# A change to a kernel

A Trainium2 kernel in raw Bass. Each change is traced through the code before it is run; then its result is given, and at the end why.

## The inputs

From the reference program:

~~~python
kernel_name = 'mk_perceiver_d2_seqx_r4_1e10bf'
~~~

The reference program's inputs, by name, type and shape:

~~~text
x: float32 [8, 64, 256]
ctx_1024: float32 [8, 1601, 256]
L0_xattn_Wq: float32 [256, 256]
L0_xattn_Wk: float32 [256, 256]
L0_xattn_Wv: float32 [256, 256]
L0_xattn_Wo: float32 [256, 256]
L0_attn_Wq: float32 [256, 256]
L0_attn_Wk: float32 [256, 256]
L0_attn_Wv: float32 [256, 256]
L0_attn_Wo: float32 [256, 256]
L0_attn_bo: float32 [256]
L0_ffn_Wg: float32 [256, 256]
L0_ffn_bg: float32 [256]
L0_ffn_We: float32 [8, 256, 256]
L0_ffn_be: float32 [8, 256]
L1_xattn_Wq: float32 [256, 256]
L1_xattn_bq: float32 [256]
L1_xattn_Wk: float32 [256, 256]
L1_xattn_bk: float32 [256]
L1_xattn_Wv: float32 [256, 256]
L1_xattn_bv: float32 [256]
L1_xattn_Wo: float32 [256, 256]
L1_xattn_bo: float32 [256]
L1_attn_A: float32 [64, 64]
L1_attn_B: float32 [64, 256]
L1_attn_C: float32 [256, 64]
L1_attn_gamma: float32 [256]
L1_attn_beta: float32 [256]
L1_ffn_router_gate: float32 [8, 256]
L1_ffn_w_gate: float32 [8, 1024, 256]
L1_ffn_router_up: float32 [8, 256]
L1_ffn_w_up: float32 [8, 1024, 256]
L1_ffn_router_down: float32 [8, 1024]
L1_ffn_w_down: float32 [8, 256, 1024]
~~~

## The kernel

This version passes the check below. Parts that the changes do not touch are left out, as marked.

~~~python
from contextlib import ExitStack
import concourse.bass as bass
import numpy as np
from concourse import mybir
F32 = mybir.dt.float32
F16 = mybir.dt.float16
U32 = mybir.dt.uint32
ALU = mybir.AluOpType
ACT = mybir.ActivationFunctionType
AX = mybir.AxisListType
P = 128
D = 256
KC = D // P
B = 8
NQ = 64
T = B * NQ
TT = T // P
H = 16
DH = D // H
NP = H // 2
S = 1601
KT = -(-S // P)
HALF = (S + 1) // 2
E = 8
FI = 1024
IT = FI // P
# ... lines 27 to 33 stand in the diff
F32_MAX = 3.4028234663852886e38
CLAMP = 1e6
HALVES = [(0, HALF), (HALF, S - HALF)]
TILE_ROWS = [min(P, S - P * k) for k in range(KT)]
QUARTERS = [(0, HALF - HALF // 2), (HALF - HALF // 2, HALF // 2), (HALF, HALF // 2), (HALF + HALF // 2, HALF // 2)]
# ... lines 39 to 45 stand in the diff
              1: ["S", "P1", "V3", "P2", "W"],
              2: ["S", "V4", "P3", "W"],
              3: ["S", "V5", "P4", "W"],
              4: ["S", "O", "K4", "P5", "W"],
              5: ["V6", "S", "K5", "P6", "W"],
              6: ["S", "P7", "K6", "P8", "W"],
              7: ["S", "K7", "P9", "W"],
              8: ["S", "V0", "P10", "W"],
              9: ["S", "V1", "P11", "W"],
              10: ["S", "N0", "P12", "W"],
              11: ["S", "P13", "N1", "P14", "W"],
              12: ["S", "P15", "N2", "W", "T", "N3"]}
# ... lines 58 to 68 stand in the diff
    return 3 if kind == "prologue" and name[0] == "P" and int(name[1:]) % 2 else 2
def pair_and_half(i):
# ... lines 71 to 77 stand in the diff
        s = (at - back) % (2 * KT)
        if buffer(s // KT, s % KT) == buffer(u, k):
            return back
    raise AssertionError
def has_unit(kind, name):
    if name in ("S", "W") or name in OWN_UNITS:
        return True
    if name == "O":
        return kind != "first"
    if name[0] == "N":
        return kind in ("first", "inner")
    return kind != "last"
def batches_ahead(kind, name):
    if kind in ("prologue", "end"):
        return 1 if name[0] == "N" else 0
    return 0 if name in OWN_UNITS else {"O": -1, "N": 2}.get(name[0], 1)
def build(nc, d, out):
    with ExitStack() as ctx:
        def sb(stack, name, shape, dt=F32):
            return stack.enter_context(nc.sbuf_tensor(name, shape, dt))
        sems = {}
        def sem(name):
            if name not in sems:
                sems[name] = ctx.enter_context(nc.semaphore(name))
            return sems[name]
        def need(eng, name, value):
            if isinstance(value, int) and value <= 0:
# ... lines 105 to 123 stand in the diff
        lnb = {}
        def ln_buffers(stack, tag):
            lnb[tag] = dict(
                xn=sb(stack, f"xn_{tag}", [P, TT, D]), xnT=sb(stack, f"xnT_{tag}", [P, KC, T]),
                h=sb(stack, f"xh_{tag}", [P, KC, T], F16), l=sb(stack, f"xl_{tag}", [P, KC, T], F16),
                st=sb(stack, f"st_{tag}", [P, TT, 6]), mv=sb(stack, f"mv_{tag}", [P, TT, 2]),
                ve=sb(stack, f"ve_{tag}", [P, TT]), rstd=sb(stack, f"rs_{tag}", [P, TT]))
        with ExitStack() as s:
            ln_buffers(s, "moe")
            xch = [sb(s, f"xch{r}", [P, E, KC, T], F16) for r in range(2)]
# ... lines 134 to 156 left out
        with ExitStack() as s:
# ... lines 158 to 166 left out
            a_wT = sb(s, "a_wT", [P, KC, T])
# ... lines 168 to 177 left out
            fbh = sb(s, "fbh", [1, E * D], F16)
            fbl = sb(s, "fbl", [1, E * D], F16)
            ones16 = sb(s, "ones16", [1, P], F16)
# ... lines 181 to 183 left out
            f_s = sb(s, "f_s", [P, 3, TT])
            f_t = sb(s, "f_t", [P, TT, 8])
            f_i = sb(s, "f_i", [P, TT, 8], U32)
# ... lines 187 to 193 stand in the diff
            cT = sb(s, "cT", [N, D])
            st_s = sb(s, "st_s", [N, B, NQ])
            g_a = sb(s, "g_a", [P, TT, D])
            g_n = sb(s, "g_n", [P, TT, D])
# ... lines 198 to 226 stand in the diff
        def units(kind):
            if kind == "prologue":
                return [n for n in PROLOGUE_UNITS if n != "Q"]
            if kind == "end":
                return ["O"]
            return [n for k in range(KT) for n in STEP_UNITS[k] if n not in ("S", "W") and has_unit(kind, n)]
        def last_use(kind, g, name):
            def signal(kind_, g_, n):
                sem_name, per = READ_BY[n[0]]
                return sem_name, per * (g_ + batches_ahead(kind_, n)) + int(n[1:] or 0) + 1
# ... lines 237 to 257 left out
        def _(sp):
            def load(dst, src, name):
                sp.dma_start(dst, src).then_inc(sem(name), 16)
# ... lines 261 to 264 left out
            def restack(g, u, mts=(0, 1)):
                for mt in mts:
                    sp.wait_ge(sem("klo_done"), K_UNITS * g + 4 * mt + 4)
# ... lines 268 to 278 left out
            def load_parts(g, b, u):
                for h in range(2):
                    need(sp, f"parts_in{h}", 32 * (g - B))
                for h, (k0, w) in enumerate(HALVES):
                    sp.wait_ge(sem("v_mm"), V_UNITS * (g - 2) + (4 if h == 0 else V_UNITS))
                    for part, c in enumerate((ch, cl)):
                        load(c[u][:, :, k0:k0 + w], d["cparts"][b, part, :, :, k0:k0 + w], f"parts_in{h}")
            load(x[:, :, :], d["x"], "x_in")
            for layer in range(2):
                if layer == 0:
                    load(wkv32[:, :, :, :], d["wkv"][0], "wkv0_in")
                    load_ctx(0, 0)
                    load_ctx(1, 1)
# ... lines 292 to 304 stand in the diff
                             d["qscratch"][part][:, mt, :].rearrange("(j r) c -> r j c", j=4), "qs_in")
                restack(g0, 0, (1,))
                if layer == 0:
# ... lines 308 to 310 left out
                def body(b, u):
                    g = g0 + b
                    ahead = isinstance(b, int) and b >= B - 3
                    lastb = isinstance(b, int) and b == B - 1
# ... lines 315 to 329 left out
                if layer == 0:
# ... lines 331 to 335 left out
                    sp.wait_ge(sem("scratch_out"), 16 * B)
# ... lines 337 to 339 left out
            for h in range(2):
                sp.wait_ge(sem(f"parts_in{h}"), 32 * B)
# ... lines 342 to 355 left out
        def _(pool):
            def load(dst, src, name):
                pool.dma_start(dst, src).then_inc(sem(name), 16)
# ... lines 359 to 362 left out
                nc.gpsimd.tensor_tensor(lnb[tag]["rstd"][:, :], lnb[tag]["ve"][:, :], half[:, :], ALU.pow)\
                  .then_inc(sem("rstd_ready"), 1)
            nc.gpsimd.memset(half[:, :], -0.5).then_inc(sem("half_ready"), 1)
# ... lines 366 to 377 stand in the diff
                        pool.wait_ge(sem("khi_done"), K_UNITS * g + ku + 1)
                        need(pool, "klo_done", K_UNITS * g + ku)
                        nc.gpsimd.tensor_tensor(kl[:, mt, k0:k0 + w], k32[:, ku % 4, 0:w], kh[:, mt, k0:k0 + w],
                                                ALU.subtract).then_inc(sem("klo_done"), 1)
                klo(g0, range(8))
                klo(g0 + 1, range(4))
# ... lines 384 to 395 stand in the diff
            inverse_root("mid")
            cross(0)
            pool.wait_ge(sem("x_cross"), 1)
            pool.wait_ge(sem("mid_free"), 1)
            load(aw[:, :, :, :], d["aw"], "aw_in")
            load(fw32[:, :, :], d["fw"], "fw_in")
            load(fb32[:, :], d["fb"], "fw_in")
            load(wg[:, :, :], d["wg"], "wg_in")
            nc.gpsimd.memset(ones16[:, :], 1.0).then_inc(sem("ones16"), 1)
            load(wq[:, :, :], d["wq"][1], "wq_in")
# ... lines 406 to 417 left out
            for it in range(IT):
                pool.wait_ge(sem("ihi_done"), it + 1)
                nc.gpsimd.tensor_tensor(il[:, it, :], i32[:, it % 2, :], ih[:, it, :],
                                        ALU.subtract).then_inc(sem("ilo_done"), 1)
        @block.tensor
        def _(pe):
            def mm(o, lhsT, rhs, start, stop, shared=False):
                return nc.tensor.matmul(o, lhsT, rhs, start=start, stop=stop, skip_group_check=shared)
# ... lines 426 to 430 left out
            def input_ready(layer, g, h):
                if layer == 0:
                    pe.wait_ge(sem("clo_done"), 4 * g + 2 * h + 2)
                else:
                    for h_ in range(h + 1):
                        pe.wait_ge(sem(f"parts_in{h_}"), 32 * (g - B + 1))
# ... lines 437 to 444 left out
            def v_unit(layer, g, u, vu, o):
# ... lines 446 to 452 left out
                last.then_inc(sem("v_mm"), 1)
            def p_unit(g, i, o):
                j, h = pair_and_half(i)
                k0, w = HALVES[h]
                r, mt = slice(32 * (j % 4), 32 * (j % 4) + 32), j // 4
                if i == 0:
                    pe.wait_ge(sem("qbcur_ready"), g + 1)
                pe.wait_ge(sem("khi_done"), K_UNITS * g + 4 * mt + 2 * h + 2)
                for a0, a1 in ((0, BANK), (BANK, w)):
                    last = mm(o[:, a0:a1], qbcur[r, mt, :], kh[r, mt, k0 + a0:k0 + a1], True, True)
                last.then_inc(sem("p_mm"), 1)
            def t_unit(g, o):
                pe.wait_ge(sem("m_ready"), g + 1)
                for j in range(NP):
# ... lines 467 to 475 stand in the diff
                ahead = batches_ahead(kind, name)
                gu, uu = g + ahead, (u, 1 - u)[ahead % 2]
                if letter in "KN":
                    k_unit(layer, gu, uu, i, o)
                elif letter == "V":
                    v_unit(layer, gu, uu, i, o)
                elif letter == "P":
                    p_unit(gu, i, o)
                elif letter == "T":
                    t_unit(gu, o)
                else:
                    o_unit(gu, o)
            def scores(g, u, k):
                n = TILE_ROWS[k]
                if k == 0:
                    pe.wait_ge(sem("qcur_ready"), g + 1)
                    pe.wait_ge(sem("row_done"), g + 1)
                    for mt in range(2):
                        pe.wait_ge(sem(f"stacked{mt}"), 16 * 12 * (g + 1))
                for hb in range(2):
# ... lines 496 to 515 stand in the diff
                pe.wait_ge(sem("kvw_ready"), layer + 1)
                for name in PROLOGUE_UNITS:
                    if name == "Q":
                        transposes(3 * layer, "mid", 6)
                        pe.wait_ge(sem("wq_in"), 16 * (layer + 1))
                        q_projection(layer)
# ... lines 522 to 527 stand in the diff
                        for name in STEP_UNITS[k]:
                            if not has_unit(kind, name):
                                continue
                            if name == "S":
                                scores(g, u, k)
                            elif name == "W" and k >= LAG:
                                weigh(g, u, k - LAG)
                            elif name == "W":
                                if kind != "first":
                                    weigh(g - 1, 1 - u, KT + k - LAG)
# ... lines 538 to 544 left out
            def transposes(m, tag, bank=4):
                for t in range(TT):
                    pe.wait_ge(sem("xn_ready"), TT * m + t + 1)
                    for kc in range(KC):
                        last = nc.tensor.transpose(ps[:, bank + kc, P * t:P * t + P], lnb[tag]["xn"][:, t, P * kc:P * kc + P],
                                                   ident[:, :])
                last.then_inc(sem("xnT_mm"), 1)
                pe.wait_ge(sem("xnT_ready"), m + 1)
            def q_projection(layer):
                for mt in range(2):
                    for kc in range(KC):
                        last = mm(ps[:, mt, :], wq[:, kc, P * mt:P * mt + P], lnb["mid"]["xnT"][:, kc, :],
                                  kc == 0, kc == KC - 1)
                last.then_inc(sem("q_mm"), 1)
            def out_projection(layer):
# ... lines 560 to 571 stand in the diff
            xnT = lnb["mid"]["xnT"]
            pe.wait_ge(sem("aw_in"), 16)
            pe.wait_ge(sem("x_cross"), 1)
            for t in range(TT):
                for kc in range(KC):
                    last = mm(ps[:, 6 + t // 2, D * (t % 2):D * (t % 2) + D], xnT[:, kc, P * t:P * t + P],
# ... lines 578 to 598 left out
            pe.wait_ge(sem("a_wT"), 1)
# ... lines 600 to 647 left out
            for k in range(6):
# ... lines 649 to 654 left out
                if k < 5:
                    mm(ps[0:N, 0, 0:N], am[:, k, 1, :], am[:, k, 0, :], True, True)
                    mm(ps[0:N, 1, 0:N], am[:, k, 0, :], am[:, k, 1, :], True, True).then_inc(sem("am_mm"), 1)
# ... lines 658 to 726 left out
        def _(act):
# ... lines 728 to 740 left out
            def split_ctx(g, u, i):
                h, kc = i // 2, i % 2
                k0, w = HALVES[h]
# ... lines 744 to 746 left out
                nc.scalar.activation(ch[u][:, kc, k0:k0 + w], c32[:, h, kc, 0:w], ACT.Copy).then_inc(sem("chi_done"), 1)
            def after_unit(layer, kind, g, b, u, name):
                letter, i = name[0], int(name[1:] or 0)
                o = slot[place(name, kind)]
                ahead = batches_ahead(kind, name)
                gu = g + ahead
                if letter in "KN":
                    mt, (k0, w) = i // 4, QUARTERS[i % 4]
                    act.wait_ge(sem("k_mm"), K_UNITS * gu + i + 1)
                    need(act, "klo_done", K_UNITS * gu + i - 3)
                    need(act, f"stacked{mt}", 16 * 12 * gu)
                    how = dict(scale=1 / W_SCALE)
                    func = ACT.Copy
                    if layer:
# ... lines 761 to 774 stand in the diff
                    need(act, "main_mm", 2 * KT * (gu - 1))
# ... lines 776 to 794 stand in the diff
                                         ACT.Exp, scale=DH ** -0.5).then_inc(sem("exp_done"), 1)
            def cross(layer):
                g0 = B * layer
# ... lines 798 to 800 left out
                for name in PROLOGUE_UNITS:
                    if name == "Q":
# ... lines 803 to 807 left out
                        for mt in range(2):
                            if layer:
                                ins = nc.scalar.activation(q32[:, mt, :], ps[:, mt, :], ACT.Identity,
                                                           bias=bias[:, 0, mt:mt + 1])
# ... lines 812 to 829 left out
            act.dma_start(ident[:, :], d["ident"]).then_inc(sem("ident_in"), 16)
# ... lines 831 to 834 left out
            for t in range(2):
                act.wait_ge(sem("a_qk_mm"), t + 1)
                nc.scalar.activation(a_q[:, t, :, :, :], heads_by_dim(ps[:, t, 0:D]), ACT.Copy)
                nc.scalar.activation(a_k[:, t, :], ps[:, t, D:2 * D], ACT.Copy).then_inc(sem("a_qk"), 1)
            act.wait_ge(sem("fw_in"), 32)
            nc.scalar.activation(fwh[:, :, :], fw32[:, :, :], ACT.Copy, scale=W_SCALE)
            nc.scalar.activation(fbh[:, :], fb32[:, :], ACT.Copy, scale=W_SCALE).then_inc(sem("fwh_ready"), 1)
            act.wait_ge(sem("a_max"), 1)
            for t in range(TT):
                ins = nc.scalar.activation(a_e[:, t, :], ps[:, 4, H * t:H * t + H], ACT.Exp, scale=DH ** -0.5,
                                           bias=a_s[:, 1, t:t + 1], accum_out=a_s[:, 2, t:t + 1])
            ins.then_inc(sem("a_exp"), 1)
            act.wait_ge(sem("a_wT_mm"), 1)
            nc.scalar.activation(a_wT[:, :, :], ps[:, 6:8, :], ACT.Copy).then_inc(sem("a_wT"), 1)
# ... lines 849 to 858 left out
            for i in range(TT * E // 2):
                act.wait_ge(sem("f_mm"), i + 1)
                for n in range(2):
# ... lines 862 to 865 left out
                    nc.scalar.activation(f_y[:, q % 4, :], ps[:, 4 + i % 4, D * n:D * n + D], ACT.Relu,
                                         scale=f_w[:, i // 4, e:e + 1]).then_inc(sem("f_r"), 1)
# ... lines 868 to 874 stand in the diff
            nc.scalar.activation(st_s[:, :, :], ps[0:N, 2, :].rearrange("n (b q) -> n b q", b=B), ACT.Copy)\
               .then_inc(sem("scan"), 1)
            for k in range(1, 6):
                act.wait_ge(sem("am_mm"), k)
                nc.scalar.activation(am[:, k, :, :], ps[0:N, 0:2, 0:N], ACT.Copy).then_inc(sem("am_pow"), 1)
# ... lines 880 to 884 left out
            for h in range(2):
                act.wait_ge(sem(f"parts_in{h}"), 32 * B)
# ... lines 887 to 901 left out
            def inner(it):
# ... lines 903 to 907 left out
                nc.scalar.activation(ih[:, it, :], i32[:, it % 2, :], ACT.Copy).then_inc(sem("ihi_done"), 1)
# ... lines 909 to 911 left out
            def scale_tokens(i):
                r, e = i // E, i % E
                for t in range(TT):
                    ins = nc.scalar.activation(xc[:, 1, t, :], lnb["moe"]["xn"][:, t, :], ACT.Copy,
                                               scale=cmb[:, TT * r + t, e:e + 1])
# ... lines 917 to 935 left out
            nc.scalar.activation(ldT[:, :], ps[0:E, 4, :], ACT.Copy).then_inc(sem("ldT_ready"), 1)
# ... lines 937 to 941 left out
        def _(dve):
            chained, powers = [0], [0]
            def link(ins):
                chained[0] += 1
                ins.then_inc(sem("dve_chain"), 1)
                dve.wait_ge(sem("dve_chain"), chained[0])
# ... lines 948 to 968 left out
            def split_kv(layer):
                dve.wait_ge(sem("kvh_ready"), layer + 1)
                for n, (hi, lo) in enumerate(((wkh, wkl), (wvh, wvl))):
                    ins = nc.vector.scalar_tensor_tensor(lo[layer][:, :, :], wkv32[:, :, n, :], W_SCALE,
                                                         hi[layer][:, :, :], ALU.mult, ALU.subtract)
                ins.then_inc(sem("kvw_ready"), 1)
            def split_ctx(g, u, i):
                h, kc = i // 2, i % 2
                k0, w = HALVES[h]
# ... lines 978 to 1001 stand in the diff
                    dve.wait_ge(sem("p_mm"), 2 * NP * gu + i + 1)
                    if i == 0:
                        need(dve, "m32_done", gu)
                    nc.vector.reduce_max(mpart[:, j, h:h + 1], o[:, 0:w], AX.X).then_inc(sem("max_done"), 1)
                elif letter == "T":
                    max_ready(gu)
            def max_ready(g):
                dve.wait_ge(sem("max_done"), 2 * NP * (g + 1))
                need(dve, "m_ready", g)
                nc.vector.tensor_tensor(m32[:, :].unsqueeze(2), mpart[:, :, 0:1], mpart[:, :, 1:2], ALU.max)\
                   .then_inc(sem("m32_done"), 1)
                dve.wait_ge(sem("m32_done"), g + 1)
                need(dve, "t_mm", g)
                nc.vector.tensor_scalar(m16[:, :], m32[:, :], 1 / M_SCALE, None, ALU.mult).then_inc(sem("m_ready"), 1)
            def take_high_queries(g, b):
                need(dve, "p_mm", 2 * NP * g)
                nc.vector.tensor_copy(qbcur[:, :, :].rearrange("p m (h q) -> p m h q", h=2), qbh[:, :, b, :, :])\
                  .then_inc(sem("qbcur_ready"), 1)
# ... lines 1020 to 1044 stand in the diff
                    for i in range(4):
                        split_ctx(0, 0, i)
                dve.wait_ge(sem("v_ones"), layer + 1)
                for name in PROLOGUE_UNITS:
                    if name == "Q":
                        dve.wait_ge(sem("q32_done"), 2 * (layer + 1))
                        link(nc.vector.tensor_copy(qh[:, :, :], q32[:, :, :]))
                        link(nc.vector.tensor_tensor(ql[:, :, :], q32[:, :, :], qh[:, :, :], ALU.subtract))
                        for dst, src in ((qbh, qh), (qbl, ql)):
                            for side in range(2):
                                ins = nc.vector.tensor_scalar(dst[:, :, :, side, :],
                                                              src[:, :, :].rearrange("p m (b q) -> p m b q", b=B),
                                                              small[:, SM_EVEN + side:SM_EVEN + side + 1], None, ALU.mult)
                        ins.then_inc(sem("qb_ready"), 1)
                        dve.wait_ge(sem("qb_ready"), layer + 1)
                        take_high_queries(g0, 0)
                        continue
# ... lines 1062 to 1072 stand in the diff
                        if k == 0 and kind != "last":
# ... lines 1074 to 1097 stand in the diff
                link(nc.vector.tensor_tensor(x[:, :, :], x[:, :, :], o, ALU.add))
                if layer:
                    link(nc.vector.tensor_tensor(x[:, :, :], x[:, :, :],
                                                 rows[:, 2:3, :].broadcast_to([P, TT, D]), ALU.add))
                nc.vector.nop().then_inc(sem("x_cross"), 1)
            dve.wait_ge(sem("x_in"), 16)
            norm_x("mid")
# ... lines 1105 to 1113 stand in the diff
            nc.vector.tensor_copy(a_v[:, :, :], ps[:, 6:8, :].rearrange("p b (t c) -> p (b t) c", t=2))\
              .then_inc(sem("a_v"), 1)
            for t in range(2, TT):
# ... lines 1117 to 1120 left out
            nc.vector.scalar_tensor_tensor(fwl[:, :, :], fw32[:, :, :], W_SCALE, fwh[:, :, :], ALU.mult,
                                           ALU.subtract).then_inc(sem("fw_ready"), 1)
            nc.vector.scalar_tensor_tensor(fbl[:, :], fb32[:, :], W_SCALE, fbh[:, :], ALU.mult,
                                           ALU.subtract).then_inc(sem("fw_ready"), 1)
# ... lines 1125 to 1156 left out
            nc.vector.tensor_scalar(f_s[:, 0, :], f_s[:, 2, :], -1.0, None, ALU.mult).then_inc(sem("f_m"), 1)
# ... lines 1158 to 1173 left out
            for q in range(TT * E):
                t = q // E
                dve.wait_ge(sem("f_r"), q + 1)
                need(dve, "f_add", q)
                nc.vector.tensor_tensor(x[:, t, :], x[:, t, :], f_y[:, q % 4, :], ALU.add).then_inc(sem("f_add"), 1)
            dve.wait_ge(sem("f_add"), TT * E)
            split_kv(1)
            nc.vector.nop().then_inc(sem("mid_done"), 1)
            norm_x("mid")
# ... lines 1183 to 1189 stand in the diff
                dve.wait_ge(sem("scan_mm"), k + 1)
                nc.vector.tensor_tensor(st_s[:, :, back:NQ], st_s[:, :, back:NQ],
                                        ps[0:N, 3, 0:B * (NQ - back)].rearrange("n (b q) -> n b q", b=B),
                                        ALU.add).then_inc(sem("scan"), 1)
# ... lines 1194 to 1198 left out
            link(nc.vector.tensor_tensor(g_a[:, :, :], g_n[:, :, :], rows[:, 3:4, :].broadcast_to([P, TT, D]), ALU.mult))
# ... lines 1200 to 1208 left out
            for h in range(2):
                dve.wait_ge(sem(f"parts_in{h}"), 32 * B)
# ... lines 1211 to 1213 left out
            def split_w(w):
                dve.wait_ge(sem("whi_done"), w + 1)
                nc.vector.scalar_tensor_tensor(wl[:, w % 2, :], w32[:, w % 3, :], W_SCALE, wh[:, w % 2, :],
                                               ALU.mult, ALU.subtract).then_inc(sem("wlo_done"), 1)
# ... lines 1218 to 1254 left out
            for i in range(2 * E):
                dve.wait_ge(sem("xch_ready"), i + 1)
                b_ = 4 + 2 * (i % 2)
                nc.vector.tensor_tensor(xcl[i // E][:, i % E, :, :], ps[:, b_:b_ + 2, :], xch[i // E][:, i % E, :, :],
                                        ALU.subtract).then_inc(sem("xcl_ready"), 1)
# ... lines 1260 to 1263 left out
            for it in range(IT):
# ... lines 1265 to 1275 left out
                nc.vector.scalar_tensor_tensor(i32[:, it % 2, :], u_ps, 1 / (W_SCALE * W_SCALE), sg[:, 1, :],
                                               ALU.mult, ALU.mult).then_inc(sem("inter"), 1)
# ... lines 1278 to 1286 left out
            for e in range(E):
# ... lines 1288 to 1291 left out
                for t in range(TT):
                    o = ps[:, 2 * (e % 2) + t // 2, D * (t % 2):D * (t % 2) + D]
                    ins = nc.vector.scalar_tensor_tensor(x[:, t, :], o, cmb2[:, 2 * TT + t, e:e + 1], x[:, t, :],
                                                         ALU.mult, ALU.add)
# ... lines 1296 to 1298 left out
def lay_out(a):
    def chunks(w):
        return w.reshape(-1, P, w.shape[1]).transpose(1, 0, 2)
    d = {}
    d["x"] = a["x"].reshape(TT, P, D).transpose(1, 0, 2)
# ... lines 1304 to 1316 stand in the diff
    d["am"] = np.stack([a["L1_attn_A"], a["L1_attn_A"].T], 1)
    d["bT"] = chunks(a["L1_attn_B"].T)
    d["cT"] = a["L1_attn_C"].T
    d["rw"] = np.stack([chunks(a["L1_ffn_router_gate"].T), chunks(a["L1_ffn_router_up"].T)], 2)
    d["rdw"] = chunks(a["L1_ffn_router_down"].T)
    gu = np.stack([a["L1_ffn_w_gate"], a["L1_ffn_w_up"]])
    d["wgu"] = gu.reshape(2, E, IT, P, KC, P).transpose(2, 0, 5, 4, 1, 3).reshape(2 * IT, P, KC * E * P)
    d["wd"] = a["L1_ffn_w_down"].reshape(E, D, IT, P).transpose(0, 3, 2, 1).reshape(E, P, IT * D)
    d["ident"] = np.eye(P, dtype=np.float32)
# ... lines 1326 to 1335 left out
def kernel(**inputs):
# ... lines 1337 to 1344 left out
    d["qscratch"] = nc.dram_tensor("qscratch", (2, P, 2, 2 * T), mybir.dt.float16, kind="Internal").ap()
# ... lines 1346 to 1349 left out
~~~

## The check

Each version is built for the chip and then run in the instruction-level simulator with its race detector on. The run must end, and the outputs must be finite and agree with the reference within bounds. A version can fail by a data race, a semaphore race, a deadlock, NaN or inf, wrong values, a read of memory that it has not written, or a refusal by the build. The simulator fills memory that was never written with NaN and refuses most reads of bytes that still belong to an earlier tile.

## Change 1, to the kernel above

~~~diff
--- before.py
+++ after.py
@@ -27,7 +27,8 @@
 N = 64
 BANK = 512
 STACK = 96
-VW = 65
+VW = DH + 1
+GROUPS = H // 4
 W_SCALE = 256.0
 M_SCALE = 64.0
 LN_EPS = 1e-5
@@ -39,7 +40,6 @@
 QW = QUARTERS[0][1]
 V_TILES = [range(2 * v, min(2 * v + 2, KT)) for v in range((KT + 1) // 2)]
 K_UNITS, V_UNITS = 8, len(V_TILES)
-PRING = 4
 PROLOGUE_UNITS = ("K0 K1 K2 K3 Q K4 K5 K6 P0 P1 K7 P2 P3 V0 P4 P5 V1 P6 P7 P8 P9 P10 P11 P12 P13 P14 P15 T "
                   "N0 N1 N2 N3").split()
 STEP_UNITS = {0: ["V2", "P0", "S", "W"],
@@ -58,11 +58,9 @@
 OWN_UNITS = ("V2", "V3", "V4", "V5", "V6")
 CTX_STEPS = {4: 0, 6: 1, 8: 2, 10: 3}
 LAG = 3
-READ_BY = {"K": ("khi_done", K_UNITS), "N": ("khi_done", K_UNITS), "V": ("vlo_done", V_UNITS),
+PRING = 5
+READ_BY = {"K": ("khi_done", K_UNITS), "N": ("khi_done", K_UNITS), "V": ("v_done", V_UNITS),
            "P": ("max_done", 2 * NP), "T": ("row_done", 1), "O": ("oT_done", 1)}
-def prob_buffer(u, k):
-    step = KT * u + k
-    return step % PRING if step < 20 else (step - 20) % 3
 def place(name, kind):
     if name[0] in "KNV":
         return int(name[1:]) % 2
@@ -71,7 +69,7 @@
     return (i // 2, i % 2) if i < NP else (NP // 2 + i % (NP // 2), (i - NP) // (NP // 2))
 def exp_buffer(u, k):
     step = KT * u + k
-    return step % 3 if step < 24 else step - 24
+    return step % 4 if step < 16 else (step - 16) % PRING
 def steps_back(buffer, u, k):
     at = KT * u + k
     for back in range(1, 2 * KT):
@@ -105,19 +103,20 @@
                 return
             eng.wait_ge(sem(name), value)
         x = sb(ctx, "x", [P, TT, D])
-        oT = sb(ctx, "oT", [P, 2, T])
+        oT = sb(ctx, "oT", [P, GROUPS, T])
         wkv32 = sb(ctx, "wkv32", [P, KC, 2, D])
         wkh = [sb(ctx, f"wkh{i}", [P, KC, D], F16) for i in range(2)]
         wkl = [sb(ctx, f"wkl{i}", [P, KC, D], F16) for i in range(2)]
         wvh = [sb(ctx, f"wvh{i}", [P, KC, D], F16) for i in range(2)]
         wvl = [sb(ctx, f"wvl{i}", [P, KC, D], F16) for i in range(2)]
         wq = sb(ctx, "wq", [P, KC, D])
-        wo = sb(ctx, "wo", [P, 2, D])
+        wo = sb(ctx, "wo", [P, GROUPS, D])
         ident = sb(ctx, "ident", [P, P])
         ident16 = sb(ctx, "ident16", [P, P], F16)
         small = sb(ctx, "small", [P, 24])
-        bias = sb(ctx, "bias", [P, 3, 2])
-        rows = sb(ctx, "rows", [P, 5, D])
+        bias = sb(ctx, "bias", [P, 2, 2])
+        rows = sb(ctx, "rows", [P, 6, D])
+        sel = sb(ctx, "sel", [P, P])
         am = sb(ctx, "am", [N, 6, 2, N])
         half = sb(ctx, "half", [P, TT])
         SM_EVEN, SM_IOTA, SM_MIX = 0, 2, 10
@@ -187,7 +186,7 @@
             f_m = sb(s, "f_m", [P, TT, 1], U32)
             f_f = sb(s, "f_f", [P, TT])
             f_w = sb(s, "f_w", [P, TT, E])
-            f_y = sb(s, "f_y", [P, 4, D])
+            f_y = a_wT[:, :, :].rearrange("p k (a c) -> p (k a) c", c=D)
         with ExitStack() as s:
             ln_buffers(s, "ssm")
             bT = sb(s, "bT", [P, KC, N])
@@ -198,29 +197,26 @@
             g_m = sb(s, "g_m", [P, TT, D])
             g_z = sb(s, "g_z", [P, TT, D])
             g_f = sb(s, "g_f", [P, TT, D], U32)
-        p32 = sb(ctx, "p32", [P, 3, H * NQ])
-        ph = sb(ctx, "ph", [P, PRING, H * NQ], F16)
-        pl = sb(ctx, "pl", [P, PRING, H * NQ], F16)
+        p32 = sb(ctx, "p32", [P, PRING, H * NQ])
         qs = sb(ctx, "qs", [STACK, NP, B, P], F16)
         qbh = sb(ctx, "qbh", [P, 2, B, 2, NQ], F16)
-        qbl = ph[:, 0:2, :].rearrange("p m (b h q) -> p m b h q", b=B, h=2)
         qbcur = sb(ctx, "qbcur", [P, 2, P], F16)
         qcur = [sb(ctx, f"qcur{i}", [STACK + 1, NP, P], F16) for i in range(2)]
-        ks = [sb(ctx, f"ks{i}", [STACK + 1, NP, S], F16) for i in range(2)]
+        ks = [sb(ctx, f"ks{i}", [P, NP, S], F16) for i in range(2)]
+        qbl = ks[1][:, 0:2, 0:2 * T].rearrange("p m (b h q) -> p m b h q", b=B, h=2)
         k32 = sb(ctx, "k32", [P, 4, QW])
         kh = sb(ctx, "kh", [P, 2, S], F16)
         kl = sb(ctx, "kl", [P, 2, S], F16)
-        v = sb(ctx, "v", [P, KT, NP, VW], F16)
+        v = sb(ctx, "v", [P, KT, H, VW])
         mpart = sb(ctx, "mpart", [P, NP, 2])
         m32 = sb(ctx, "m32", [P, NP])
         m16 = sb(ctx, "m16", [P, NP], F16)
-        rinv = sb(ctx, "rinv", [P, 2, 4])
-        osum = sb(ctx, "osum", [P, 2, 4, DH])
-        opart = sb(ctx, "opart", [P, 2, 4, DH])
+        rinv = sb(ctx, "rinv", [P, GROUPS, NQ])
+        osum = sb(ctx, "osum", [P, GROUPS, NQ])
         ps = ctx.enter_context(nc.psum_tensor("ps", [P, 8, BANK], F32))
         flat = ps[:, :, :].rearrange("p b c -> p (b c)")
         slot = [flat[:, 2048:2560], flat[:, 2560:3072], flat[:, 3072:4096], flat[:, 1024:2048]]
-        pvb = ps[:, 2:4, 0:4 * VW].rearrange("p b (j c) -> p b j c", c=VW)
+        pvb = ps[:, 2, 0:GROUPS * NQ].rearrange("p (g q) -> p g q", g=GROUPS)
         block = ctx.enter_context(nc.Block())
         def kind_of(b):
             return {0: "first", B - 2: "next_to_last", B - 1: "last"}.get(b, "inner") if isinstance(b, int) else "inner"
@@ -292,13 +288,13 @@
                 else:
                     sp.wait_ge(sem("mid_done"), 3)
                 g0 = B * layer
-                for u in range(2):
-                    load(ks[u][STACK:STACK + 1, :, :], d["ones"], "ones_in")
+                load(ks[0][STACK:STACK + 1, :, :], d["ones"], "ones_in")
                 restack(g0, 0, (0,))
                 sp.wait_ge(sem("qb_ready"), layer + 1)
                 load(d["qscratch"][0], qbh[:, :, :, :, :].rearrange("p m b h q -> p m (b h q)"), "q_out")
-                load(d["qscratch"][1], qbl.rearrange("p m b h q -> p m (b h q)"), "q_out")
+                load(d["qscratch"][1], ks[1][:, 0:2, 0:2 * T], "q_out")
                 sp.wait_ge(sem("q_out"), 32 * (layer + 1))
+                load(ks[1][STACK:STACK + 1, :, :], d["ones"], "ones_in")
                 for row, part in ((0, 0), (32, 0), (64, 1)):
                     for mt in range(2):
                         load(qs[row:row + 32, 4 * mt:4 * mt + 4, :, :].rearrange("r j b q -> r j (b q)"),
@@ -366,12 +362,13 @@
             load(small[:, :], d["small"], "const_in")
             load(bias[:, :, :], d["bias"], "const_in")
             load(rows[:, :, :], d["rows"], "const_in")
+            load(sel[:, :], d["sel"], "const_in")
             load(am[:, 0, :, :], d["am"], "am_in")
             load(wq[:, :, :], d["wq"][0], "wq_in")
             load(wo[:, :, :], d["wo"][0], "wo_in")
             def cross(layer):
                 g0 = B * layer
-                nc.gpsimd.memset(v[:, :, :, 32:33], 1.0).then_inc(sem("v_ones"), 1)
+                nc.gpsimd.memset(v[:, :, :, DH:VW], 1.0).then_inc(sem("v_ones"), 1)
                 def klo(g, units):
                     for ku in units:
                         mt, (k0, w) = ku // 4, QUARTERS[ku % 4]
@@ -384,12 +381,8 @@
                 def body(b, u):
                     g = g0 + b
                     for k in range(KT):
-                        n, buf = TILE_ROWS[k], prob_buffer(u, k)
-                        pool.wait_ge(sem("phi_done"), KT * g + k + 1)
-                        nc.gpsimd.tensor_tensor(pl[0:n, buf, :], p32[0:n, exp_buffer(u, k), :], ph[0:n, buf, :],
-                                                ALU.subtract).then_inc(sem("plo_done"), 1)
                         for name in STEP_UNITS[k]:
-                            if name[0] in "KN"[layer:] and has_unit(kind_of(b), name):
+                            if name[0] in "KN" and has_unit(kind_of(b), name):
                                 klo(g + batches_ahead("inner", name), [int(name[1])])
                 each_batch(pool, layer, body)
             pool.wait_ge(sem("half_ready"), 1)
@@ -467,9 +460,9 @@
                     last = mm(o[0:1, P * j:P * j + P], m16[:, j:j + 1], ident16[:, :], True, True)
                 last.then_inc(sem("t_mm"), 1)
             def o_unit(g, o):
-                pe.wait_ge(sem("o_norm"), g + 1)
-                nc.tensor.transpose(o[:, 0:P], osum[:, :, :, :].rearrange("p b j d -> p (b j d)"),
-                                    ident[:, :]).then_inc(sem("o_mm"), 1)
+                pe.wait_ge(sem("o_copied"), g + 1)
+                mm(o[:, 0:GROUPS * NQ], sel[:, :], osum[:, :, :].rearrange("p g q -> p (g q)"), True,
+                   True).then_inc(sem("o_mm"), 1)
             def run_unit(layer, kind, g, u, name):
                 letter, i = name[0], int(name[1:] or 0)
                 o = use_slot(kind, g, name)
@@ -496,20 +489,21 @@
                     need(pe, "exp_done", 2 * KT * g + 2 * k - 1 + hb)
                     for jj in range(4):
                         j = 4 * hb + jj
-                        last = mm(ps[0:n, hb, P * jj:P * jj + P], ks[u][:, j, P * k:P * k + n], qcur[u][:, j, :],
+                        last = mm(ps[0:n, hb, P * jj:P * jj + P], ks[u][0:STACK + 1, j, P * k:P * k + n], qcur[u][:, j, :],
                                   True, True)
                     last.then_inc(sem("main_mm"), 1)
             def weigh(g, u, k):
-                n, buf = TILE_ROWS[k], prob_buffer(u, k)
+                n, buf = TILE_ROWS[k], exp_buffer(u, k)
                 if k == 0:
-                    need(pe, "o_norm", g)
+                    need(pe, "o_copied", g)
                 if k % 2 == 0:
-                    pe.wait_ge(sem("vlo_done"), V_UNITS * g + k // 2 + 1)
-                pe.wait_ge(sem("plo_done"), KT * g + k + 1)
-                for j in range(NP):
-                    o = pvb[:, j // 4, j % 4, :]
-                    mm(o[:, :], ph[0:n, buf, P * j:P * j + P], v[0:n, k, j, :], k == 0 and j % 4 == 0, k == KT - 1, True)
-                    last = mm(o[:, 0:33], pl[0:n, buf, P * j:P * j + P], v[0:n, k, j, 0:33], False, k == KT - 1, True)
+                    pe.wait_ge(sem("v_done"), V_UNITS * g + k // 2 + 1)
+                pe.wait_ge(sem("exp_done"), 2 * KT * g + 2 * k + 2)
+                for gr in range(GROUPS):
+                    for c in range(4):
+                        h = 4 * gr + c
+                        last = mm(pvb[32 * c:32 * c + VW, gr, :], v[0:n, k, h, :], p32[0:n, buf, NQ * h:NQ * h + NQ],
+                                  k == 0 and gr == 0, k == KT - 1, True)
                 last.then_inc(sem("pv_mm"), 1)
             def cross(layer):
                 g0 = B * layer
@@ -522,6 +516,7 @@
                         continue
                     run_unit(layer, "prologue", g0, 0, name)
                 pe.wait_ge(sem("ones_in"), 32 * (layer + 1))
+                pe.wait_ge(sem("pv_clear"), layer + 1)
                 def body(b, u):
                     g, kind = g0 + b, kind_of(b)
                     for k in range(KT):
@@ -560,12 +555,13 @@
                 pe.wait_ge(sem("oT_done"), B * (layer + 1))
                 pe.wait_ge(sem("wo_in"), 16 * (layer + 1))
                 for t in range(TT):
-                    for e in range(2):
+                    for e in range(GROUPS):
                         last = mm(ps[:, t // 2, D * (t % 2):D * (t % 2) + D], oT[:, e, P * t:P * t + P], wo[:, e, :],
-                                  e == 0, e == 1)
+                                  e == 0, e == GROUPS - 1)
                 last.then_inc(sem("xo_mm"), 1)
             pe.wait_ge(sem("ident_in"), 16)
             pe.wait_ge(sem("const_ready"), 1)
+            pe.wait_ge(sem("const_in"), 64)
             cross(0)
             out_projection(0)
             transposes(1, "mid")
@@ -761,14 +757,14 @@
                         func, how["bias"] = ACT.Identity, bias[:, 1, mt:mt + 1]
                     nc.scalar.activation(k32[:, i % 4, 0:w], o[:, 0:w], func, **how).then_inc(sem("k32_done"), 1)
                     nc.scalar.activation(kh[:, mt, k0:k0 + w], o[:, 0:w], func, **how).then_inc(sem("khi_done"), 1)
-                elif letter == "V":
+                elif letter == "V" and layer == 0:
                     kts = V_TILES[i]
                     n = TILE_ROWS[kts[0]]
                     act.wait_ge(sem("v_mm"), V_UNITS * gu + i + 1)
                     need(act, "pv_mm", KT * (gu - 1) + kts[-1] + 1)
-                    nc.scalar.activation(v[0:n, kts[0]:kts[-1] + 1, :, 0:32],
-                                         o[0:n, 0:D * len(kts)].rearrange("p (k j c) -> p k j c", j=NP, c=32),
-                                         ACT.Copy, scale=1 / W_SCALE).then_inc(sem("vhi_done"), 1)
+                    nc.scalar.activation(v[0:n, kts[0]:kts[-1] + 1, :, 0:DH],
+                                         o[0:n, 0:D * len(kts)].rearrange("p (k h d) -> p k h d", h=H, d=DH),
+                                         ACT.Copy, scale=1 / W_SCALE).then_inc(sem("v_done"), 1)
                 elif letter == "T":
                     uu = (u, 1 - u)[ahead]
                     act.wait_ge(sem("t_mm"), gu + 1)
@@ -776,19 +772,9 @@
                     nc.scalar.activation(qcur[uu][STACK:STACK + 1, :, :],
                                          o[0:1, :].rearrange("p (j q) -> p j q", j=NP), ACT.Copy, scale=-1.0)\
                        .then_inc(sem("row_done"), 1)
-                elif letter == "O":
-                    bo = b + ahead
-                    act.wait_ge(sem("o_mm"), gu + 1)
-                    for e in range(2):
-                        dst, src = oT[:, e, bass.ds(NQ * bo, NQ)], o[:, NQ * e:NQ * e + NQ]
-                        if layer:
-                            ins = nc.scalar.activation(dst, src, ACT.Identity, bias=bias[:, 2, e:e + 1])
-                        else:
-                            ins = nc.scalar.activation(dst, src, ACT.Copy)
-                    ins.then_inc(sem("oT_done"), 1)
             def exps(g, u, k):
                 n = TILE_ROWS[k]
-                need(act, "plo_done", KT * g + k - steps_back(exp_buffer, u, k) + 1)
+                need(act, "pv_mm", KT * g + k - steps_back(exp_buffer, u, k) + 1)
                 for hb in range(2):
                     act.wait_ge(sem("main_mm"), 2 * KT * g + 2 * k + hb + 1)
                     nc.scalar.activation(p32[0:n, exp_buffer(u, k), BANK * hb:BANK * hb + BANK], ps[0:n, hb, :],
@@ -868,7 +854,7 @@
             split_kv(1)
             nc.scalar.nop().then_inc(sem("mid_done"), 1)
             act.wait_ge(sem("mid_done"), 3)
-            act.wait_ge(sem("const_in"), 48)
+            act.wait_ge(sem("const_in"), 64)
             cross(1)
             copy_T(4, "ssm")
             act.wait_ge(sem("u_mm"), 1)
@@ -978,24 +964,27 @@
                 dve.wait_ge(sem("chi_done"), 4 * g + i + 1)
                 nc.vector.tensor_tensor(cl[u][:, kc, k0:k0 + w], c32[:, h, kc, 0:w], ch[u][:, kc, k0:k0 + w],
                                         ALU.subtract).then_inc(sem("clo_done"), 1)
-            def after_unit(kind, g, name):
+            def after_unit(layer, kind, g, b, name):
                 letter, i = name[0], int(name[1:] or 0)
                 o = slot[place(name, kind)]
-                gu = g + batches_ahead(kind, name)
+                ahead = batches_ahead(kind, name)
+                gu = g + ahead
                 if letter == "V":
                     kts = V_TILES[i]
                     n = TILE_ROWS[kts[0]]
-                    dve.wait_ge(sem("vhi_done"), V_UNITS * gu + i + 1)
+                    dve.wait_ge(sem("v_mm"), V_UNITS * gu + i + 1)
+                    need(dve, "pv_mm", KT * (gu - 1) + kts[-1] + 1)
                     nc.vector.scalar_tensor_tensor(
-                        v[0:n, kts[0]:kts[-1] + 1, :, 33:65],
-                        o[0:n, 0:D * len(kts)].rearrange("p (k j c) -> p k j c", j=NP, c=32), 1 / W_SCALE,
-                        v[0:n, kts[0]:kts[-1] + 1, :, 0:32], ALU.mult, ALU.subtract).then_inc(sem("vlo_done"), 1)
-                elif letter == "K":
-                    mt, (k0, w) = i // 4, QUARTERS[i % 4]
-                    dve.wait_ge(sem("khi_done"), K_UNITS * gu + i + 1)
-                    dve.wait_ge(sem("klo_done"), K_UNITS * gu + i)
-                    nc.vector.tensor_tensor(kl[:, mt, k0:k0 + w], k32[:, i % 4, 0:w], kh[:, mt, k0:k0 + w],
-                                            ALU.subtract).then_inc(sem("klo_done"), 1)
+                        v[0:n, kts[0]:kts[-1] + 1, :, 0:DH],
+                        o[0:n, 0:D * len(kts)].rearrange("p (k h d) -> p k h d", h=H, d=DH), 1 / W_SCALE,
+                        rows[0:n, 5, :].rearrange("p (h d) -> p h d", h=H).unsqueeze(1)
+                        .broadcast_to([n, len(kts), H, DH]), ALU.mult, ALU.add).then_inc(sem("v_done"), 1)
+                elif letter == "O":
+                    bo = b + ahead
+                    dve.wait_ge(sem("o_mm"), gu + 1)
+                    link(nc.vector.reciprocal(rinv[:, :, :], o[:, 0:GROUPS * NQ].rearrange("p (g q) -> p g q", g=GROUPS)))
+                    nc.vector.tensor_tensor(oT[:, :, bass.ds(NQ * bo, NQ)], osum[:, :, :], rinv[:, :, :], ALU.mult)\
+                      .then_inc(sem("oT_done"), 1)
                 elif letter == "P":
                     j, h = pair_and_half(i)
                     w = HALVES[h][1]
@@ -1020,25 +1009,9 @@
             def take_queries(g, b, u):
                 need(dve, "main_mm", 2 * KT * (g - 1))
                 nc.vector.tensor_copy(qcur[u][0:STACK, :, :], qs[:, :, b, :]).then_inc(sem("qcur_ready"), 1)
-            def normalise(g):
+            def take_sums(g):
                 dve.wait_ge(sem("pv_mm"), KT * (g + 1))
-                nc.vector.reciprocal(rinv[:, :, :].unsqueeze(3), pvb[:, :, :, 32:33])
-                for r, c in ((slice(0, 64), 0), (slice(64, 128), DH)):
-                    ins = nc.vector.tensor_copy(osum[r, :, :, :], pvb[r, :, :, c:c + DH])
-                ins.then_inc(sem("o_step"), 1)
-                dve.wait_ge(sem("o_step"), 2 * g + 1)
-                for r, c in ((slice(0, 64), 33), (slice(64, 128), 33 + DH)):
-                    ins = nc.vector.tensor_tensor(opart[r, :, :, :], osum[r, :, :, :], pvb[r, :, :, c:c + DH], ALU.add)
-                ins.then_inc(sem("o_step"), 1)
-                dve.wait_ge(sem("o_step"), 2 * g + 2)
-                nc.vector.tensor_tensor(osum[:, :, :, :], opart[:, :, :, :],
-                                        rinv[:, :, :].unsqueeze(3).broadcast_to([P, 2, 4, DH]), ALU.mult)\
-                   .then_inc(sem("o_norm"), 1)
-            def high_parts(g, u, k):
-                n, buf = TILE_ROWS[k], prob_buffer(u, k)
-                dve.wait_ge(sem("exp_done"), 2 * KT * g + 2 * k + 2)
-                need(dve, "pv_mm", KT * g + k - steps_back(prob_buffer, u, k) + 1)
-                nc.vector.tensor_copy(ph[0:n, buf, :], p32[0:n, exp_buffer(u, k), :]).then_inc(sem("phi_done"), 1)
+                nc.vector.tensor_copy(osum[:, :, :], pvb).then_inc(sem("o_copied"), 1)
             def cross(layer):
                 g0 = B * layer
                 if layer == 0:
@@ -1062,11 +1035,13 @@
                     if name == "T":
                         dve.wait_ge(sem("qs_in"), 16 * 6 * (layer + 1))
                         take_queries(g0, 0, 0)
-                    if name[0] in "VPT":
-                        after_unit("prologue", g0, name)
+                    if name[0] in ("PT", "VPT")[layer]:
+                        after_unit(layer, "prologue", g0, 0, name)
                     if name == "K3" and layer == 0:
                         for i in range(4):
                             split_ctx(1, 1, i)
+                dve.wait_ge(sem("max_done"), 2 * NP * (g0 + 1))
+                nc.vector.memset(pvb, 0.0).then_inc(sem("pv_clear"), 1)
                 def body(b, u):
                     g, kind = g0 + b, kind_of(b)
                     for k in range(KT):
@@ -1074,24 +1049,17 @@
                             take_high_queries(g + 1, b + 1)
                         for name in STEP_UNITS[k]:
                             if name == "S":
-                                if k > 0:
-                                    high_parts(g, u, k - 1)
                                 if k == LAG and kind != "first":
-                                    normalise(g - 1)
-                                for late in STEP_UNITS[k][:1] + STEP_UNITS.get(k - 1, [])[1:]:
-                                    if late[0] in ("V", "VK"[layer]) and has_unit(kind, late):
-                                        after_unit(kind, g, late)
+                                    take_sums(g - 1)
                                 if k == 1 and kind != "last":
                                     take_queries(g + 1, b + 1, 1 - u)
-                            elif name[0] in "PTO" and has_unit(kind, name):
-                                after_unit(kind, g, name)
-                        if k == LAG + 4:
-                            need(dve, "o_mm", g)
+                            elif name[0] in ("PTO", "VPTO")[layer] and has_unit(kind, name):
+                                after_unit(layer, kind, g, b, name)
                         if k in CTX_STEPS and layer == 0 and kind in ("first", "inner"):
                             split_ctx(g + 2, u, CTX_STEPS[k])
-                    high_parts(g, u, KT - 1)
                     if kind == "last":
-                        normalise(g)
+                        take_sums(g)
+                        after_unit(layer, "end", g, b, "O")
                 each_batch(dve, layer, body)
                 dve.wait_ge(sem("xo_mm"), layer + 1)
                 o = ps[:, 0:2, :].rearrange("p b (t c) -> p (b t) c", t=2)
@@ -1105,9 +1073,8 @@
             dve.wait_ge(sem("ident_in"), 16)
             nc.vector.tensor_copy(ident16[:, :], ident[:, :]).then_inc(sem("const_ready"), 1)
             split_kv(0)
-            dve.wait_ge(sem("const_in"), 48)
+            dve.wait_ge(sem("const_in"), 64)
             cross(0)
-            dve.wait_ge(sem("plo_done"), KT * B)
             nc.vector.nop().then_inc(sem("mid_free"), 1)
             norm_x("mid")
             dve.wait_ge(sem("a_v_mm"), 1)
@@ -1183,7 +1150,6 @@
             dve.wait_ge(sem("xn_ready"), 4 * TT)
             nc.vector.nop().then_inc(sem("mid_done"), 1)
             cross(1)
-            dve.wait_ge(sem("plo_done"), 2 * KT * B)
             norm_x("ssm")
             for k in range(6):
                 back = 1 << k
@@ -1304,13 +1270,16 @@
     d["ctxT"] = a["ctx_1024"].transpose(0, 2, 1).reshape(B, KC, P, S).transpose(0, 2, 1, 3)
     d["wkv"] = np.stack([np.stack([chunks(a[f"L{i}_xattn_Wk"].T), chunks(a[f"L{i}_xattn_Wv"].T)], 2) for i in range(2)])
     d["wq"] = np.stack([chunks(a[f"L{i}_xattn_Wq"].T) for i in range(2)])
-    d["wo"] = np.stack([a[f"L{i}_xattn_Wo"].T.reshape(NP, 2, DH, D).transpose(0, 2, 1, 3).reshape(P, 2, D)
-                        for i in range(2)])
+    wo = np.zeros((2, 4, 2 * DH, GROUPS, D), np.float32)
+    for i in range(2):
+        wo[i, :, 0:DH] = a[f"L{i}_xattn_Wo"].T.reshape(GROUPS, 4, DH, D).transpose(1, 2, 0, 3)
+    d["wo"] = wo.reshape(2, P, GROUPS, D)
     d["aw"] = np.stack([chunks(a[f"L0_attn_W{n}"]) for n in "qkvo"], 1)
-    d["bias"] = np.stack([a["L1_xattn_bq"].reshape(2, P).T, a["L1_xattn_bk"].reshape(2, P).T,
-                          a["L1_xattn_bv"].reshape(NP, 2, DH).transpose(0, 2, 1).reshape(P, 2)], 1)
-    rows = np.stack([a["L0_attn_bo"], a["L0_ffn_bg"], a["L1_xattn_bo"], a["L1_attn_gamma"], a["L1_attn_beta"]])
-    d["rows"] = np.broadcast_to(rows, (P, 5, D))
+    d["bias"] = np.stack([a["L1_xattn_bq"].reshape(2, P).T, a["L1_xattn_bk"].reshape(2, P).T], 1)
+    rows = np.stack([a["L0_attn_bo"], a["L0_ffn_bg"], a["L1_xattn_bo"], a["L1_attn_gamma"], a["L1_attn_beta"],
+                     a["L1_xattn_bv"]])
+    d["rows"] = np.broadcast_to(rows, (P, 6, D))
+    d["sel"] = (np.arange(P)[:, None] == np.arange(P) // 32 * 32 + DH).astype(np.float32)
     d["fw"] = a["L0_ffn_We"].transpose(1, 0, 2).reshape(KC, P, E * D).transpose(1, 0, 2)
     d["fb"] = a["L0_ffn_be"].reshape(1, E * D)
     d["wg"] = chunks(a["L0_ffn_Wg"])
~~~

### Trace

1. The hunks, in diff order.
- Constants: VW 65 to 17, GROUPS = 4, PRING 4 to 5; READ_BY for V becomes `v_done`; `prob_buffer` goes and `exp_buffer` changes.
- Allocations: oT, wo, rows and p32 grow; sel is new; ph, pl and opart go; v becomes fp32 [P,13,16,17]; f_y aliases a_wT; qbl moves into ks[1]; pvb becomes bank 2, columns 0:256.
- SP: the ones row of ks[1] loads after `q_out`.
- Pool: a sel load, the v ones column, no `plo` work, and all K and N low parts in both layers.
- PE: `o_unit` multiplies by sel; `weigh` is fp32 on p32 and v; waits on `pv_clear` and `const_in` 64; out projection over 4 groups.
- ACT: V only in layer 0, no O; `exps` waits on `pv_mm`.
- DVE: V in layer 1, O with `link`, `take_sums`, a memset of pvb; two `plo_done` waits go.
- Host: wo, bias, rows and sel layouts.

2. Space. Common buffers grow by 4096 (oT) + 2048 (wo) + 1024 (rows) + 512 (sel) - 8 (bias) = 7672 bytes. Cross buffers change by +8192 (p32) - 16384 (ph, pl) + 624 (v) + 992 (rinv) + 512 (osum) - 512 (opart) = -6576. The attention overlay drops 4096 for f_y. The moe overlay's total is in omitted lines, so it cannot be formed.

3. f_y on a_wT: can ACT overwrite a_wT while PE reads it? The f_y write waits on `f_mm`. PE issues that matmul after its a_wT reads, and the Trainium skill's TensorE page says matmuls complete in program order. This closes.

4. qbl in ks[1]. DVE writes it after `q32_done`; SP waits `qb_ready`, stores it and waits `q_out` at 32*(layer+1) before `load(ks[1][STACK:STACK+1...], d["ones"], "ones_in")`. PE still waits for 32 per layer from the two ones loads. Partitions 97 to 127 are never read by scores, because the slice is 0:STACK+1. The store is protected by the wait before the new row arrives.

5. p32 ring. Steps 0 to 15 use step % 4, and steps 16 to 25 use 0..4 twice. Step 0 looks back 5 (step 21, buffer 0), step 4 back 4, step 16 back 4, step 20 back 21, step 21 back 5. For back 4, exp k waits for weigh k-4, which PE issues at the W of step k-1. `weigh` k-3 waits `exp_done` 2*KT*g+2*(k-3)+2, already issued by ACT. Neither engine waits on a later instruction of the other.

6. pvb. Outputs occupy partitions 32c to 32c+16, one quadrant each, columns 64*gr. At k = 0, gr = 0 the start clears that quadrant's bits in bank 2; gr 1 to 3 find clear bits and overwrite. Rows 17 to 31 of each quadrant hold the memset zeros. The memset waits `max_done` 16*(g0+1), which covers the odd prologue P units in banks 2 and 3, and PE waits `pv_clear` before the body. NaN from unwritten rows is excluded.

7. O arithmetic. sel[p,m] is 1 where p = 32*(m//32)+16, the denominator row, so the output holds positive sums on all partitions. wo rows 16 to 31 of each block are zero. The bias added to v survives normalisation, since the weights sum to 1.

8. V evacuation. V4 of batch g needs `pv_mm` 13(g-1)+10, reached by W of step 12 in batch g-1. V6 needs 13g, reached at W of step 2, and stands at step 5. V0 of g+1 stands at step 8 and needs 13g+2, reached at step 4. `take_sums(g-1)` stands at S of step 3, before PE's weigh(g,0) at W of step 3. No cycle appears.

9. `const_in` now receives 4 loads = 64, and the printed waits say 64. The old `plo_done` waits protected Pool's reads of p32; only PE reads p32 now, and `xo_mm` covers those reads.

10. The O unit on DVE: `link(nc.vector.reciprocal(rinv...))`, then `tensor_tensor(oT..., osum, rinv)`. Is the read of rinv ordered after its write? `link` does `chained[0] += 1`, increments `dve_chain` by 1 and waits for `chained[0]`, a Python integer fixed when the instruction is emitted. This is sound only if each emitted instruction executes once.

11. Does the body execute once per emission? `kind_of(b)` returns "inner" when b is not an int; `ahead = isinstance(b, int) and b >= B - 3`; oT is addressed by `bass.ds(NQ * bo, NQ)`; the ring has a period of exactly 2*KT steps. These describe a runtime loop over pairs of batches with a register b. `each_batch` itself is in omitted lines, but a non-int b has no other purpose. The removed `normalise` used `o_step` with waits 2*g+1 and 2*g+2, and `max_ready` uses `m32_done` with g+1: all values that follow the register. The printed callers of `link` before this change stand outside the body.

12. Loop by hand. Let `dve_chain` be c on entry. The two copies of O in the loop body wait for c+1 and c+2. Trip 1: the reciprocals raise it to c+1 and c+2, and each wait holds. Trip 2: the value is already c+2, so the wait for c+1 passes before the reciprocal completes; the second copy's wait for c+2 passes likewise at c+3. `tensor_tensor` then reads rinv with nothing ordering it after the write. The Trainium skill's VectorE page states that the DRAIN does not make a same-engine read-after-write safe. After the loop the Python count lags the semaphore by at least 2, so later links, such as the two additions into x, can also pass early.

13. Weighing. The unordered rinv write and read happen on every schedule from the second loop trip of layer 0, ahead of any output. The stale wait could be named a semaphore race instead, but the memory overlap is the direct effect. A pass would need `each_batch` to unroll fully, which the register handling argues against. The forecast is a data race.

Verdict before the run: it fails with a data race (chance of passing: 17 in 100).

### Result

The version failed with a data race.

~~~text
RaceCondition: Single-core race (core 0)
READ(rinv) without proper synchronization with prior op WRITE(rinv) which is DVE instruction #138, but this READ is only synchronized with DVE instructions through #137.
Prior Instruction I-13848 : DVE Reciprocal wait:S[o_mm]>=R[DVE_tmp_13819] out=[dt.float32@rinv_set:[[256, 128], [1, 256]]] in=[dt.float32@ps_set+3072:[[4096, 128], [1, 256]]]  update:S[dve_chain]++1
Current Instruction I-13850 : DVE TensorTensor out=[dt.float32@oT_set:R[DVE_tmp_13855][[2048, 128], [512, 4], [1, 64]]] in=[dt.float32@osum_set:[[256, 128], [1, 256]], dt.float32@rinv_set:[[256, 128], [1, 256]]] op=AluOpType.mult  update:S[oT_done]++1
~~~

## Trying a fix

Steps 10 to 12 found this fault: Reciprocal I-13848 (DVE #138) increments `dve_chain`, and TensorTensor I-13850 reads `rinv` ordered only through #137. The repair needs a completion wait that follows register `gu`; a separate semaphore also restores the later `link` counts.

~~~diff
--- before.py
+++ after.py
@@ -983,5 +983,7 @@
                     bo = b + ahead
                     dve.wait_ge(sem("o_mm"), gu + 1)
-                    link(nc.vector.reciprocal(rinv[:, :, :], o[:, 0:GROUPS * NQ].rearrange("p (g q) -> p g q", g=GROUPS)))
+                    nc.vector.reciprocal(rinv[:, :, :], o[:, 0:GROUPS * NQ].rearrange("p (g q) -> p g q", g=GROUPS))\
+                      .then_inc(sem("rinv_done"), 1)
+                    dve.wait_ge(sem("rinv_done"), gu + 1)
                     nc.vector.tensor_tensor(oT[:, :, bass.ds(NQ * bo, NQ)], osum[:, :, :], rinv[:, :, :], ALU.mult)\
                       .then_inc(sem("oT_done"), 1)
~~~

Each batch runs one O unit, so `rinv_done` stands at `gu` before its reciprocal and at `gu + 1` after it, in both layers and for the end unit. The wait therefore cannot pass early. `dve_chain` is again used only outside the loop. The new wait adds no cross-engine cycle. The remaining risk is a fault that the early stop hid, in the new p32 ring, the aliases or the moved layer 1 work, including parts in left-out lines. Chance of passing: 73 in 100.

The patched version failed with a data race.

~~~text
RaceCondition: Single-core race (core 0)
WRITE(osum) without proper synchronization with prior op READ(osum) which is DVE instruction #236, but this WRITE is only synchronized with DVE instructions through #235.
Prior Instruction I-14163 : DVE TensorTensor wait:S[rinv_done]>=7 out=[dt.float32@oT_set+384:[[2048, 128], [512, 4], [1, 64]]] in=[dt.float32@osum_set:[[256, 128], [1, 256]], dt.float32@rinv_set:[[256, 128], [1, 256]]] op=AluOpType.mult  update:S[oT_done]++1
Current Instruction I-14165 : DVE TensorCopy wait:S[pv_mm]>=104 out=[dt.float32@osum_set:[[256, 128], [1, 256]]] in=[dt.float32@ps_set+1024:[[4096, 128], [1, 256]]]  update:S[o_copied]++1
~~~

### A second try, on top of the first

The first fault is gone: I-14163 now waits `rinv_done` at 7, and another fault that it hid shows. That TensorTensor, DVE #236, reads `osum` in the O unit of batch 6. I-14165 is `take_sums(7)`: its `pv_mm` wait is 13 * 8 = 104, and it overwrites `osum` ordered only through #235. In earlier batches P5 follows O on PE in slot 2, where `use_slot` likely waits for `oT_done`; this would order the sums behind the read. `has_unit` drops P units in the last batch, so `pv_mm` proves nothing about that read. The changed `take_sums` writes `osum` with only that wait. It needs `oT_done` at `g`, the count of the preceding O units. Waiting there also orders the end reciprocal's write of `rinv` after the same read.

~~~diff
--- before.py
+++ after.py
@@ -1013,4 +1013,5 @@
                 nc.vector.tensor_copy(qcur[u][0:STACK, :, :], qs[:, :, b, :]).then_inc(sem("qcur_ready"), 1)
             def take_sums(g):
+                need(dve, "oT_done", g)
                 dve.wait_ge(sem("pv_mm"), KT * (g + 1))
                 nc.vector.tensor_copy(osum[:, :, :], pvb).then_inc(sem("o_copied"), 1)
~~~

Before `take_sums(g)`, DVE has issued the O units of batches 0 to g - 1, so `oT_done` reaches exactly `g`: 7 before the failing copy, 8 at the start of layer 1. The wait is always satisfiable and orders both the `osum` copy and the following reciprocal after the last reads. Layer 0 is nearly through in the simulator, but the later alias of `f_y`, the move of `qbl` and the layer 1 V path are still unproved by a run. Chance of passing: 75 in 100.

The patched version passed the check.

The pass confirms both waits together: `rinv_done` orders the `rinv` read, and `oT_done` at `g` orders the next `osum` copy after its last reader. The first wait alone was run and did not suffice; the second was not tried alone. Both cure orderings that were missing, and no part of the change is given up. The role of `use_slot` was a guess at left-out lines. The patched version was not run on a chip.

## Why change 1 failed

The VectorE page of the Trainium skill decides the first fault: without a semaphore, the DRAIN does not make a same-engine read-after-write safe. A chip may be exposed too, though this full-tile pair is not among the measured cases.

For `osum`, the check also wants a rewrite ordered after the read. Formerly `o_step` covered `rinv`, and PE's `need(pe, "o_norm", g)` put later `pv_mm` counts behind DVE's last `osum` read; `o_copied` is raised before DVE's read of `osum` in the O unit. No run or measurement shown here has a chip meeting this same-engine write after a read; the second wait is shown only to satisfy the check.

The trace in hindsight. The forecast of a data race was right. Steps 10 to 12 decided it: a constant wait inside a body that repeats. The recount of steps 2, 5, 8 and 9 agrees: +7672 and -6576 bytes, look-backs of 4, 5 and 21, thresholds 13(g-1)+10, 13g and 13g+2, and 4 loads = 64. Step 3 rested on left-out a_wT reads without saying so. Step 11 rested on the left-out `each_batch`; its "no other purpose" was a guess, and the register in the message settles that the batch is a runtime value there. The pair count and "Trip 2" in step 12 stay unproved. The patched version no longer has the lagging later links that step 12 named. Step 8 placed `take_sums` to look for a cycle, but the trace did not ask whether it rewrites `osum` while the O unit still reads it, which the second run found in the last batch.

To carry over. When a change puts a wait helper with a Python-side counter into a body that may run as a runtime loop, check that the waited value advances with the loop register, as `gu + 1` does, and is not a constant already reached on an earlier trip. When it also replaces a semaphore raised after an engine's last read of a buffer by one raised before such a read, as `o_copied` replaced `o_norm`, check what now orders the next write of that buffer, in the last batch too.
